# Two-layer decoder with attention, retention, cross-attention and mixture-of-experts feed-forward

A Trainium2 kernel in Tile, and a series of changes to it. Each change is traced through the code, then its result is given.

The kernel keeps 2048 token rows in SBUF as `xs`, 16 tiles of 128 rows, and runs layer 0 (`attention`, a `cross` stage, capacity-limited experts) and then layer 1 (`retention`, a second `cross` stage, experts in 23 blocks of 256 slots). TensorE multiplies into PSUM banks, mostly with operands split into a high and a low part; VectorE, ScalarE and GpSimd normalise and split between them, VectorE and ScalarE evacuate, and DMAs move rows between SBUF and DRAM. `slot_lists` gives each expert slot a token to gather and a row to scatter to, and the scatter in `results` adds expert outputs to rows that `stored` wrote earlier. In layer 1, `together` interleaves `chunk` and `group` generators in rounds: each running generator advances to its next `yield`, and then new ones start. Dependencies are tracked per tile in the order in which the code issues the accesses, and each tag's slots are reused once earlier tiles have been fully accessed.

## The inputs

The reference program's inputs, by name, type and shape:

~~~text
x: float32 [2, 1024, 256]
ctx_1024: float32 [2, 64, 256]
mask_1x1xSxS2_bk0: bool [1, 1, 1024, 64]
mask_Bx1x1xS2_bf1: bool [2, 1, 1, 64]
L0_attn_Wq: float32 [256, 256]
L0_attn_Wk: float32 [256, 256]
L0_attn_Wv: float32 [256, 256]
L0_attn_Wo: float32 [256, 256]
L0_attn_quadrant_weights: float32 [4]
L0_xattn_Wq: float32 [256, 256]
L0_xattn_bq: float32 [256]
L0_xattn_Wk: float32 [256, 256]
L0_xattn_bk: float32 [256]
L0_xattn_Wv: float32 [256, 256]
L0_xattn_bv: float32 [256]
L0_xattn_Wo: float32 [256, 256]
L0_xattn_bo: float32 [256]
L0_ffn_router_weight: float32 [8, 256]
L0_ffn_ff_pre_act_weight: float32 [8, 1024, 256]
L0_ffn_gate_weight: float32 [8, 1024, 256]
L0_ffn_ff_post_act_weight: float32 [8, 256, 1024]
L1_attn_WQ: float32 [16, 16, 256]
L1_attn_WK: float32 [16, 16, 256]
L1_attn_WV: float32 [16, 16, 256]
L1_attn_WO: float32 [256, 256]
L1_attn_gamma: float32 [256]
L1_attn_beta: float32 [256]
L1_xattn_Wq: float32 [256, 256]
L1_xattn_bq: float32 [256]
L1_xattn_Wk: float32 [256, 256]
L1_xattn_bk: float32 [256]
L1_xattn_Wv: float32 [256, 256]
L1_xattn_bv: float32 [256]
L1_xattn_Wo: float32 [256, 256]
L1_xattn_bo: float32 [256]
L1_ffn_gate_w: float32 [256, 8]
L1_ffn_gate_b: float32 [8]
L1_ffn_w1: float32 [8, 256, 1024]
L1_ffn_b1: float32 [8, 1024]
L1_ffn_w2: float32 [8, 1024, 256]
L1_ffn_b2: float32 [8, 256]
~~~

## The kernel

This version passes the check below. Parts that the changes do not touch are left out, as marked.

~~~python
from contextlib import ExitStack
import numpy as np
import concourse.bass as bass
import concourse.tile as tile
from concourse import mybir
from concourse._compat import with_exitstack
F32 = mybir.dt.float32
BF16 = mybir.dt.bfloat16
FR = mybir.dt.float32r
I32 = mybir.dt.int32
U8 = mybir.dt.uint8
AF = mybir.ActivationFunctionType
ALU = mybir.AluOpType
AX = mybir.AxisListType
PSUM = bass.MemoryType.PSUM
DRAM = bass.MemoryType.DRAM
P = 128
B, S, D = 2, 1024, 256
H, DH = 16, 16
S2 = 64
NT = B * S // P
TB = S // P
KD = D // P
E, FF = 8, 1024
NF = FF // P
CAP = 640
CT = CAP // P
FC = E * CAP
BLK = 256
NB = 23
EPS_LN = 1e-5
EPS_W = 1.1920929e-07
def _columns(*widths):
    at, n = {}, 0
    for name, w in widths:
        at[name] = (n, n + w)
        n += w
    return at, n
_PACK, NPACK = _columns(
    ("ident", 128), ("idx", 8), ("rev", 8), ("hi", 128), ("blk8", 8), ("half", 2),
    ("iota", 128), ("pid", 1), ("spare", 1), ("who", 32),
)
_DECAY, NDECAY = _columns(("bmd", 256), ("dec", 2), ("odd", 2))
def constants():
    p = np.arange(P)
    packed = np.zeros((P, NPACK), np.float32)
    decay = np.zeros((P, NDECAY), np.float32)
    def put(name, a):
        c, at = (packed, _PACK) if name in _PACK else (decay, _DECAY)
        lo, hi = at[name]
        c[:, lo:hi] = np.asarray(a).reshape(P, hi - lo)
    put("ident", np.eye(P))
    gamma = 1.0 - 2.0 ** (-5.0 - np.arange(H, dtype=np.float64))
    row = gamma[np.arange(2)[None, :] * 8 + p[:, None] // DH]
    put("dec", row**P)
    same = (p[:, None] // DH) == (p[None, :] // DH)
    put("bmd", same[:, None, :] * (row**P)[:, :, None])
    put("odd", np.stack([p // DH % 2 == 0, p // DH % 2 == 1], 1))
    put("idx", np.broadcast_to(np.arange(8), (P, 8)))
    put("rev", np.broadcast_to(8 - np.arange(8), (P, 8)))
    put("hi", p[None, :] > p[:, None])
    put("iota", np.broadcast_to(p, (P, P)))
    put("pid", p)
    put("spare", B * S + p)
    put("who", np.broadcast_to(1 + np.arange(NT) * P + p[:, None, None], (P, 2, NT)))
    put("blk8", (p[:, None] // 16) == np.arange(8)[None, :])
    put("half", (p[:, None] // 64) == np.arange(2)[None, :])
    angle = (np.float32(10.0) ** (np.float32(-4.0) * (np.arange(0, DH, 2, dtype=np.float32) / np.float32(DH)))).astype(np.float32)
    na = (np.arange(S, dtype=np.float32)[:, None] * angle[None, :]).astype(np.float64)
    cs, sn = np.cos(na), np.sin(na)
    grow = gamma[None, :] ** p[:, None]
    decay2 = np.stack([grow, 1.0 / grow], 1)
    def turned(t):
        t = t.reshape(TB, P, 1, 1, DH) * decay2[None, :, :, :, None]
        return t.reshape(TB, P, 2 * D)
    turn = np.stack([turned(np.repeat(cs, 2, 1)), turned(np.stack([-sn, sn], -1).reshape(S, DH))], 2)
    turn = turn.reshape(TB * P, 4 * D).astype(np.float32)
    digits = np.array([d << (27 - 3 * n) for n in range(10) for d in range(8)], np.int32)
    return packed, decay, turn, np.ascontiguousarray(np.broadcast_to(digits, (P, 80)))
@with_exitstack
def decoder(ctx: ExitStack, tc: tile.TileContext, a: dict, out: bass.AP):
    nc = tc.nc
    V, A, G, T = nc.vector, nc.scalar, nc.gpsimd, nc.tensor
    cp = ctx.enter_context(tc.tile_pool(name="cp", bufs=1))
    wts = ctx.enter_context(tc.tile_pool(name="wts", bufs=1))
    nrm = ctx.enter_context(tc.tile_pool(name="nrm", bufs=4))
    dr = ctx.enter_context(tc.tile_pool(name="dr", bufs=1, space=DRAM))
    banks = {}
    def psum(name):
        return banks["pool"].tile([P, 512], F32, tag="sm", name=name)
    xall = cp.tile([P, NT, D], F32, name="xall")
    xs = [xall[:, i, :] for i in range(NT)]
    pack = cp.tile([P, NPACK], F32, tag="pack", name="pack")
    nc.scalar.dma_start(pack, a["pack"])
    def load_x(i, n):
        nc.sync.dma_start(
            xall[:, i : i + n, :], a["x"][i * P : (i + n) * P, :].rearrange("(t p) d -> p t d", p=P)
        )
    def const(name):
        lo, hi = _PACK[name]
        return pack[:, lo:hi]
    ident = const("ident")
    def weight(name, tag, pool=None):
        tag = tag if pool else {"wq": "w0", "wk": "w1", "wv": "w0", "wo": "w1"}[tag]
        w = (pool or wts).tile([P, KD, D], F32, tag=tag, name=name, bufs=8 if pool else None)
        nc.sync.dma_start(w, a[name].rearrange("(k p) n -> p k n", p=P))
        return w
    def column(name, n=KD):
        w = cp.tile([P, n], F32, tag=name, name=name)
        nc.scalar.dma_start(w, a[name])
        return w
    def spread(name, n):
        w = cp.tile([P, n], F32, tag=name, name=name)
        nc.scalar.dma_start(w, a[name].partition_broadcast(P))
        return w
    mhalf = cp.tile([P, H], F32, tag="mhalf", name="mhalf")
    G.memset(mhalf, -0.5)
    def layernorm(i, pool, tag, name):
        st = nrm.tile([P, 6], F32, tag="st", name=f"st_{name}")
        V.bn_stats(st, xs[i])
        mv = nrm.tile([P, 2], F32, tag="mv", name=f"mv_{name}")
        V.bn_aggr(mv, st)
        rs = nrm.tile([P, 1], F32, tag="rs", name=f"rs_{name}")
        G.tensor_scalar_add(rs, mv[:, 1:2], EPS_LN)
        G.tensor_tensor(rs, rs, mhalf[:, 0:1], ALU.pow)
        xn = pool.tile([P, D], F32, tag=tag, name=f"xn_{name}")
        V.tensor_scalar(xn, xs[i], mv[:, 0:1], rs, ALU.subtract, ALU.mult)
        return xn
    def normalised(tiles, pool, tag, name):
        n = len(tiles)
        mv = nrm.tile([P, n, 2], F32, tag="mv", name=f"mv_{name}")
        for j, i in enumerate(tiles):
            st = nrm.tile([P, 6], F32, tag="st", name=f"st_{name}_{i}")
            V.bn_stats(st, xs[i])
            V.bn_aggr(mv[:, j, :], st)
        rs = nrm.tile([P, n], F32, tag="rs", name=f"rs_{name}")
        G.tensor_scalar_add(rs, mv[:, :, 1], EPS_LN)
        G.tensor_tensor(rs, rs, mhalf[:, 0:n], ALU.pow)
        for j, i in enumerate(tiles):
            xn = pool.tile([P, D], F32, tag=tag, name=f"xn_{name}_{i}", bufs=2 if tag == "xc" else 3)
            V.tensor_scalar(xn, xs[i], mv[:, j, 0:1], rs[:, j : j + 1], ALU.subtract, ALU.mult)
            yield i, xn
    def split(pool, tag, src, name, bufs=None, rounder=None, taker=None):
        shape = list(src.shape)
        hi = pool.tile(shape, FR, tag=f"{tag}h", name=f"{name}h", bufs=bufs)
        lo = pool.tile(shape, FR, tag=f"{tag}l", name=f"{name}l", bufs=bufs)
        (rounder or A.copy)(hi, src)
        (taker or V).tensor_tensor(lo, src, hi.bitcast(F32), ALU.subtract)
        return hi, lo
    def halved(b, name, xtp):
        hi = xtp.tile([P, KD, S], FR, tag="xh", name=f"xh_{name}_{b}", bufs=1)
        lo = xtp.tile([P, KD, S], FR, tag="xl", name=f"xl_{name}_{b}", bufs=1)
# ... lines 153 to 163 left out
    def product(out_, l, r, n=KD):
        todo = [(u, v, k) for u, v in ((1, 0), (0, 1), (0, 0)) for k in range(n)]
        for i, (u, v, k) in enumerate(todo):
            T.matmul(out_, l(u, k), r(v, k), start=i == 0, stop=i == len(todo) - 1)
    def attention():
        with ExitStack() as st:
            big = st.enter_context(tc.tile_pool(name="big", bufs=3, space=PSUM))
            acc = st.enter_context(tc.tile_pool(name="acc", bufs=1, space=PSUM))
            sm = st.enter_context(tc.tile_pool(name="sm", bufs=4, space=PSUM))
            banks["pool"] = sm
            sp = st.enter_context(tc.tile_pool(name="at1", bufs=1))
            s2 = st.enter_context(tc.tile_pool(name="at2", bufs=2))
# ... lines 176 to 180 left out
            id16 = sp.tile([P, P], BF16, name="id16")
            V.tensor_copy(id16, ident)
            def mixed_keys():
                qm = sp.tile([P, 1], F32, name="qm")
                V.tensor_reduce(qm, qw, AX.X, ALU.max, negate=True)
                qe = sp.tile([P, 4], F32, name="qe")
                A.activation(qe, qw, AF.Exp, bias=qm)
                qs_ = sp.tile([P, 1], F32, name="qs")
# ... lines 189 to 191 left out
                wkm = sp.tile([P, KD, D], F32, name="wkm")
# ... lines 193 to 195 left out
                for r in range(2):
                    mix = s2.tile([P, KD * H, hh], F32, name=f"mix{r}", tag="mix")
# ... lines 198 to 203 left out
            NS = 6 * DH
            stacks = []
            for r in range(3):
                q = [sp.tile([NS + 3, 4, 512], BF16, name=f"qstack{r}_{n}") for n in range(2)]
                k = sp.tile([NS + 3, 4, S], BF16, name=f"kstack{r}")
# ... lines 209 to 212 left out
            def project(b, m, side):
                w, order = ((wq, (0, 0, 0, 1, 1, 2)), (wk, (0, 1, 2, 0, 1, 0)))[side]
                pc = s2.tile([P, 3, S], BF16, tag=f"pc{side}", bufs=2, name=f"pc{side}_{b}_{m}")
                for n in range(2):
# ... lines 217 to 222 left out
                    r1 = s2.tile([P, 512], F32, tag="r1", name=f"r1_{b}_{m}_{side}_{n}")
# ... lines 224 to 232 left out
                away = dr.tile([3, P, S], BF16, name=f"away{side}_{b}_{m}")
# ... lines 234 to 247 left out
            def values(b):
                vg = []
                for g in range(4):
                    v = s2.tile([P, TB, 4, 32], F32, tag="vg", name=f"vg{b}_{g}", bufs=5)
# ... lines 252 to 267 left out
            def maxima(u, i):
                t, n, j = i // 8, i // 4 % 2, i % 4
                if i % 32 == 0:
                    shifts[u] = s2.tile([P, 4, 4, 2], F32, tag="mx", name=f"mx{u}_{t}")
# ... lines 272 to 280 left out
            def shift(u, n):
                neg = s2.tile([P, 16], F32, tag="neg", name=f"neg{u}_{n}")
# ... lines 283 to 285 left out
                parts = s2.tile([P, 3, 16], BF16, tag="np", name=f"np{u}_{n}")
# ... lines 287 to 290 left out
                ps = sm.tile([48, P], BF16, tag="sm", name=f"psh{u}_{n}")
                T.transpose(ps, parts.rearrange("p r x -> p (r x)"), id16)
                sh = s2.tile([48, P], BF16, tag="sh", name=f"sh{u}_{n}")
                A.copy(sh, ps)
                away = dr.tile([3, 4, 512], BF16, name=f"shift{u}_{n}")
# ... lines 296 to 299 left out
            def ahead(n):
                for _ in range(min(n, len(queue))):
                    maxima(*queue.pop(0))
            post, prep = [], []
            def step():
                for work in (post, prep):
                    while work:
                        if next(work[0], work) is not work:
                            break
                        work.pop(0)
            def weigh(u, n, o, kt, es):
                b, g = units[u]
                for j in range(4):
                    T.matmul(
                        o[32 * j : 32 * j + 32, :], vals[b][g][:, kt, j, :], es[j],
                        start=kt == 0, stop=kt == TB - 1,
                    )
                if kt == TB - 1:
                    osb = s2.tile([P, 512], F32, tag="osb", name=f"osb{u}_{n}")
                    A.copy(osb, o)
                    post.append(normalise(u, n, osb))
            def normalise(u, n, osb):
                b, g = units[u]
                if g == 0 and n == 0:
                    on[b] = s2.tile([P, TB, H, DH], F32, tag="on", name=f"on{b}", bufs=1)
# ... lines 325 to 327 left out
                rd = s2.tile([P, 4, 4], F32, tag="rd", name=f"rd{u}_{n}")
# ... lines 329 to 350 left out
            def attend(u, n):
                b, g = units[u]
                qs, ks = stacks[u % 3]
                o = acc.tile([P, 512], F32, tag="acc", name=f"o{u}_{n}")
                for kt in range(TB):
                    es = []
                    for j in range(4):
                        sc = big.tile([P, 512], F32, tag="big", name=f"sc{u}_{kt}_{j}_{n}")
# ... lines 359 to 361 left out
                        e = s2.tile([P, 512], F32, tag="es", name=f"es{u}_{kt}_{j}_{n}", bufs=8)
# ... lines 363 to 371 left out
            def finished(g):
                try:
                    while True:
                        next(g)
                except StopIteration as end:
                    return end.value
            def all_of(*gens):
                for g in gens:
                    for _ in g:
                        pass
# ... lines 382 to 393 left out
            def second_row():
                xT[1] = yield from halved(1, "at", sp)
                for m in range(2):
                    for side in range(2):
                        yield from project(1, m, side)
                        yield
# ... lines 400 to 408 left out
    def cross(st, pre, mask_of):
        sp = st.enter_context(tc.tile_pool(name=f"{pre}1", bufs=1))
        s2 = st.enter_context(tc.tile_pool(name=f"{pre}2", bufs=2))
# ... lines 412 to 421 left out
        kT = sp.tile([P, KD, P], F32, name=f"{pre}kT")
# ... lines 423 to 431 left out
        for b in range(B):
            kk = s2.tile([P, 2, 8, S2], F32, tag="at", name=f"{pre}kk{b}", bufs=4)
# ... lines 434 to 445 left out
            vs = s2.tile([P, D], F32, tag="vs", name=f"{pre}vs{b}")
            V.tensor_tensor(vs, ps[:, 0:D], bv, ALU.add)
            vv = sp.tile([P, 8, 2, DH], F32, name=f"{pre}vb{b}")
# ... lines 449 to 453 left out
        def group(b, n, after):
            tiles = [b * TB + 2 * n + tt for tt in range(2)]
            name = f"{pre}{b}_{n}"
            xh = s2.tile([P, KD, 2 * P], FR, tag="xh", name=f"xh{name}", bufs=1)
            xl = s2.tile([P, KD, 2 * P], FR, tag="xl", name=f"xl{name}", bufs=1)
# ... lines 459 to 469 left out
            qT = s2.tile([P, 2, 2 * P], F32, tag="qT", name=f"qT{name}", bufs=1)
# ... lines 471 to 480 left out
            for tt in range(2):
                tok = slice(tt * P, (tt + 1) * P)
                nm = f"{name}_{tt}"
                at = s2.tile([P, H, S2], F32, tag="at", name=f"at{nm}", bufs=4)
                mx = s2.tile([P, H], F32, tag="mx", name=f"mx{nm}")
# ... lines 486 to 498 left out
                sm_ = s2.tile([P, H], F32, tag="sum", name=f"sum{nm}")
# ... lines 500 to 505 left out
            aT = s2.tile([P, 8, 2 * P], F32, tag="aT", name=f"aT{name}", bufs=1)
# ... lines 507 to 515 left out
            oT = s2.tile([P, 2, 2 * P], F32, tag="oT", name=f"oT{name}", bufs=1)
# ... lines 517 to 536 left out
    def mask0(pool):
        raw = pool.tile([P, TB, S2], U8, name="mask0r")
        nc.scalar.dma_start(raw, a["mask0"].rearrange("(t p) s -> p t s", p=P))
        off = pool.tile([P, TB, S2], U8, name="mask0o")
        V.tensor_scalar(off, raw, 0.0, None, ALU.is_equal)
        low = pool.tile([P, 1], F32, name="mask0l")
        V.memset(low, -1000.0)
        def masked(sc, qp, kb, m, tok, b, t):
            product(sc, lambda r, _: qp[r][:, m, tok], lambda r, _: kb[r][:, m, :], 1)
            V.copy_predicated(
                sc.rearrange("p (h s) -> p h s", s=S2), off[:, t].unsqueeze(1).to_broadcast([P, 8, S2]),
                low.unsqueeze(2).to_broadcast([P, 8, S2]),
            )
        return masked
    def mask1(pool):
        raw = pool.tile([1, B, S2], U8, name="mask1r")
        nc.scalar.dma_start(raw, a["mask1"].rearrange("(o b s) -> o b s", o=1, b=B))
        mk = pool.tile([1, B, S2], F32, name="mask1m")
        V.tensor_copy(mk, raw)
        row = pool.tile([1, B, 8, S2], FR, name="mask1n")
        for h in range(8):
            V.tensor_scalar(row[:, :, h], mk, -1.0, 2.0**100, ALU.add, ALU.mult)
        one = pool.tile([1, P], FR, name="mask1one")
        V.tensor_copy(one, const("who")[0:1, 0:1].to_broadcast([1, P]))
        def masked(sc, qp, kb, m, tok, b, t):
            T.matmul(sc, one, row[:, b].rearrange("p h s -> p (h s)"), start=True, stop=False)
            for u, v in ((1, 0), (0, 1), (0, 0)):
                T.matmul(sc, qp[u][:, m, tok], kb[v][:, m, :], start=False, stop=(u, v) == (0, 0))
        return masked
    def together(rounds):
        rounds, running = iter(rounds), []
        while True:
            new = next(rounds, None)
            if new is None and not running:
                return
            running = [r for r in running if next(r, running) is not running]
            for r in new or ():
                if next(r, running) is not running:
                    running.append(r)
    def bc8(m):
        return m.unsqueeze(2).to_broadcast([P, NT, E])
    def e8(name):
        lo, hi = _PACK[name]
        return pack[:, lo:hi].unsqueeze(1).to_broadcast([P, NT, E])
    def router(pool, pre, rw):
        lg = pool.tile([P, NT, E], F32, name=f"{pre}lg")
        rows = dr.tile([B * S, D], F32, name=f"{pre}rows")
        def score(tiles):
            xns = list(normalised(tiles, nrm, "xr", f"{pre}{tiles[0]}"))
            for i, xn in xns:
                nc.sync.dma_start(rows[i * P : (i + 1) * P, :], xn)
            yield
            xTs = []
            for i, xn in xns:
                ps = psum(f"{pre}pl{i}")
                for k in range(KD):
                    T.transpose(ps[:, k * P : (k + 1) * P], xn[:, k * P : (k + 1) * P], ident)
                xT = nrm.tile([P, KD, P], F32, tag="xT", name=f"{pre}xT{i}", bufs=2)
                A.copy(xT, ps[:, 0:D].rearrange("p (k n) -> p k n", k=KD))
                xTs.append(xT)
            yield
            for (i, _), xT in zip(xns, xTs):
                ps = psum(f"{pre}lg{i}")[:, 0:E]
                for k in range(KD):
                    T.matmul(ps, xT[:, k, :], rw[:, k, :], start=k == 0, stop=k == KD - 1)
                A.copy(lg[:, i, :], ps)
        return score, lg, rows
    def top2(pool, lg, name):
        def small(tag, n=E):
            return pool.tile([P, NT, n] if n > 1 else [P, NT], F32, name=f"{name}{tag}")
        m = small("m", 1)
        V.reduce_max(m, lg, AX.X)
        pr = small("p")
        V.tensor_tensor(pr, lg, bc8(m), ALU.subtract)
        A.activation(pr, pr, AF.Exp)
        s = small("s", 1)
        V.reduce_sum(s, pr, AX.X)
        V.reciprocal(s, s)
        V.tensor_tensor(pr, pr, bc8(s), ALU.mult)
        hots = []
        ws = pool.tile([P, 2, NT], F32, name=f"{name}w")
        for r in range(2):
            V.reduce_max(ws[:, r], pr, AX.X)
            hot = small(f"h{r}")
            V.tensor_tensor(hot, pr, bc8(ws[:, r]), ALU.is_equal)
            V.tensor_tensor(hot, hot, e8("rev"), ALU.mult)
            f = small(f"f{r}", 1)
            V.reduce_max(f, hot, AX.X)
            V.tensor_tensor(hot, hot, bc8(f), ALU.is_equal)
            if r == 0:
                rest = small("rest")
                V.scalar_tensor_tensor(rest, hot, -2.0, pr, ALU.mult, ALU.add)
                pr = rest
            hots.append(hot)
        over_sum(pool, ws, f"{name}o")
        return hots, ws
    def over_sum(pool, ws, name):
        tot = pool.tile([P, NT], F32, name=f"{name}tot")
        V.tensor_tensor(tot, ws[:, 0], ws[:, 1], ALU.add)
        V.tensor_scalar(tot, tot, EPS_W, None, ALU.max)
        V.reciprocal(tot, tot)
        V.tensor_tensor(ws, ws, tot.unsqueeze(1).to_broadcast([P, 2, NT]), ALU.mult)
    def before(pool, m, name):
# ... lines 640 to 643 left out
        c = [pool.tile([P, NT, E], F32, name=f"{name}c{n}") for n in range(2)]
# ... lines 645 to 655 left out
    def chosen(pool, hots, table, name):
        out_ = pool.tile([P, 2, NT], F32, name=name)
        for r in range(2):
            t = pool.tile([P, NT, E], F32, name=f"{name}t{r}")
            V.tensor_tensor(t, hots[r], table, ALU.mult)
            V.reduce_sum(out_[:, r], t, AX.X)
        return out_
    def slot_lists(pool, keep, slot, ws, groups, name):
        si = pool.tile([P, 2 * NT], I32, name=f"{name}si")
        V.tensor_copy(si, slot.rearrange("p r i -> p (r i)"))
        at = pool.tile([P, 2, 2 * NT], I32, name=f"{name}at")
        V.tensor_scalar(at[:, 0], si, 7, None, ALU.logical_shift_right)
        V.tensor_scalar(at[:, 1], si, 127, None, ALU.bitwise_and)
        af = pool.tile([P, 2, 2 * NT], F32, name=f"{name}af")
        V.tensor_copy(af, at)
        shape = [P, 2 * NT, groups]
        col = pool.tile(shape, F32, name=f"{name}col")
        V.tensor_tensor(
            col, const("iota")[:, 0:groups].unsqueeze(1).to_broadcast(shape),
            af[:, 0].unsqueeze(2).to_broadcast(shape), ALU.is_equal,
        )
        vals = pool.tile([P, 2 * NT, 2, groups], F32, name=f"{name}vals")
        V.tensor_tensor(vals[:, :, 0], col, const("who").unsqueeze(2).to_broadcast(shape), ALU.mult)
        G.tensor_tensor(
            vals[:, :, 1], col, ws.rearrange("p r i -> p (r i)").unsqueeze(2).to_broadcast(shape), ALU.mult
        )
        ps = psum(f"{name}pls")[:, 0 : 2 * groups]
        for n in range(2 * NT):
            row = pool.tile([P, P], F32, tag=f"{name}row", name=f"{name}row{n}", bufs=8)
            V.tensor_scalar(row, const("iota"), af[:, 1, n : n + 1], None, ALU.is_equal)
            T.matmul(
                ps, row, vals[:, n].rearrange("p v g -> p (v g)"), start=n == 0, stop=n == 2 * NT - 1
            )
        w = keep.tile([P, groups], F32, name=f"{name}w")
        A.copy(w, ps[:, groups : 2 * groups])
        who = pool.tile([P, groups], F32, name=f"{name}who")
        V.tensor_scalar(who, ps[:, 0:groups], -1.0, 0.0, ALU.add, ALU.max)
        none = pool.tile([P, groups], F32, name=f"{name}none")
        V.tensor_scalar(none, ps[:, 0:groups], 0.0, const("spare"), ALU.is_equal, ALU.mult)
        tok = keep.tile([P, groups], I32, name=f"{name}tok")
        V.tensor_copy(tok, who)
        dst = keep.tile([P, groups], I32, name=f"{name}dst")
        V.tensor_tensor(dst, who, none, ALU.add)
        return tok, dst, w
    def gathered(pool, rows, tok, groups, name, bufs=2):
        n = len(groups)
        hi = pool.tile([P, KD, n * P], FR, tag="xh", name=f"xh{name}", bufs=bufs)
        lo = pool.tile([P, KD, n * P], FR, tag="xl", name=f"xl{name}", bufs=bufs)
        for j, g in enumerate(groups):
            xe = pool.tile([P, D], F32, tag="xe", name=f"xe{name}_{j}", bufs=6)
            G.indirect_dma_start(
                out=xe, out_offset=None, in_=rows,
                in_offset=bass.IndirectOffsetOnAxis(ap=tok[:, g : g + 1], axis=0),
            )
            ps = psum(f"pxe{name}_{j}")[:, 0:D].rearrange("p (k n) -> p k n", k=KD)
            for k in range(KD):
                T.transpose(ps[:, k, :], xe[:, k * P : (k + 1) * P], ident)
            cols = slice(j * P, (j + 1) * P)
            A.copy(hi[:, :, cols], ps)
            V.tensor_tensor(lo[:, :, cols], ps, hi[:, :, cols].bitcast(F32), ALU.subtract)
        return hi, lo
    def results(pool, sums, ps, w, dst, g, name):
        ye = pool.tile([P, D], F32, tag="ye", name=f"ye{name}", bufs=4)
        A.activation(ye, ps, AF.Copy, scale=w[:, g : g + 1])
        G.indirect_dma_start(
            out=sums, out_offset=bass.IndirectOffsetOnAxis(ap=dst[:, g : g + 1], axis=0),
            in_=ye, in_offset=None, compute_op=ALU.add,
        )
    def stored(i, sums):
        nc.sync.dma_start(sums[i * P : (i + 1) * P, :], xs[i])
    sums0 = dr.tile([(NT + 1) * P, D], F32, name="sums0")
    def clear_spare():
        with tc.tile_pool(name="clr", bufs=1) as pool:
            zero = pool.tile([P, D], F32, name="zero")
            G.memset(zero, 0.0)
            for sums in (sums0, out):
                nc.sync.dma_start(sums[NT * P :, :], zero)
    def reloaded(i):
        nc.sync.dma_start(xs[i], sums0[i * P : (i + 1) * P, :])
    def capacity_lists(rp, keep_pool, lg):
        hots, ws = top2(rp, lg, "mo")
        we = rp.tile([P, NT, E], F32, name="we")
        tmp = rp.tile([P, NT, E], F32, name="wtmp")
# ... lines 739 to 743 left out
        digits = rp.tile([P, 10, 8], I32, name="digits")
        nc.sync.dma_start(digits, a["digits"].rearrange("p (n d) -> p n d", d=8))
        found = [rp.tile([P, 8, E], F32, name=f"found{n}") for n in range(2)]
        V.memset(found[0][:, 0], 0.0)
        r2 = rp
        for n in range(10):
            f, g = found[n % 2], found[(n + 1) % 2]
            cand = rp.tile([P, 7, E], I32, tag="cand", name=f"cand{n}", bufs=2)
# ... lines 752 to 756 left out
            for h in range(2):
                half = slice(h * NT // 2, (h + 1) * NT // 2)
                ge = rp.tile([P, NT // 2, 7, E], BF16, tag="ge", name=f"ge{n}_{h}", bufs=2)
# ... lines 760 to 775 left out
        keep = rp.tile([P, NT, E], BF16, name="keep")
        V.tensor_tensor(keep, we, least, ALU.is_gt)
        same = rp.tile([P, NT, E], BF16, name="same")
# ... lines 779 to 782 left out
        left = rp.tile([P, E], F32, name="left")
# ... lines 784 to 788 left out
        row = rp.tile([P, NT, E], F32, name="row")
# ... lines 790 to 798 left out
    def expert_weights(e, which):
        out_ = []
        for name, tag, axis in which:
            src = a[name][e].rearrange("(k p) n -> p k n", p=P)
            halves = []
            for h in range(2):
                part = src[:, :, h * 512 : (h + 1) * 512] if axis else src[:, 4 * h : 4 * h + 4, :]
                w = ffw.tile([P, part.shape[1], part.shape[2]], F32, tag="raw", name=f"{name}{e}_{h}", bufs=4)
# ... lines 807 to 810 left out
    def capacity_experts(rows, tok, dst, w):
        s2 = ffw
        NH = CAP // 2
        for e in range(E):
# ... lines 815 to 818 left out
            hh = s2.tile([P, NF, CAP], FR, tag="hh", name=f"hh{e}", bufs=1)
            hl = s2.tile([P, NF, CAP], FR, tag="hl", name=f"hl{e}", bufs=1)
            for f in range(NF):
                h, fo = divmod(f, 4)
                for n in range(2):
                    cols = slice(n * NH, (n + 1) * NH)
                    ps = [psum(f"ph{e}_{f}_{n}_{m}") for m in range(2)]
                    for m, w_ in enumerate((wg, wp)):
                        product(
                            ps[m][:, 0:NH], lambda r, k: w_[h][r][:, k, fo * P : (fo + 1) * P],
                            lambda r, k: (xh, xl)[r][:, k, cols],
                        )
                    sg = s2.tile([P, NH], F32, tag="sg", name=f"sg{e}_{f}_{n}", bufs=3)
# ... lines 832 to 835 left out
            for c in range(CT):
                ps = psum(f"pye{e}_{c}")
                product(
                    ps[:, 0:D], lambda r, f: (hh, hl)[r][:, f, c * P : (c + 1) * P],
                    lambda r, f: wo[f // 4][r][:, f % 4, :], NF,
                )
                results(s2, sums0, ps[:, 0:D], w, dst, e * CT + c, f"m{e}_{c}")
    def rsqrt(pool, va, n, name):
        y = pool.tile([P, n], F32, tag="rsy", name=f"rsy{name}")
        yi = y.bitcast(I32)
        V.tensor_scalar(yi, va.bitcast(I32), 1, None, ALU.logical_shift_right)
        V.tensor_scalar(yi, yi, -1.0, float(0x5F3759DF), ALU.mult, ALU.add)
        t = pool.tile([P, n], F32, tag="rst", name=f"rst{name}")
        for _ in range(4):
            V.tensor_tensor(t, y, y, ALU.mult)
            V.scalar_tensor_tensor(t, t, -0.5, va, ALU.mult, ALU.mult)
            V.scalar_tensor_tensor(y, t, 1.5, y, ALU.add, ALU.mult)
        return y
    def retention(st, ready):
        if True:
            sp = st.enter_context(tc.tile_pool(name="re1", bufs=1))
            s2 = st.enter_context(tc.tile_pool(name="re2", bufs=2))
            wqk = [sp.tile([P, KD, 2 * D], FR, name=f"wqk{r}") for r in range(2)]
# ... lines 859 to 868 left out
            for k in range(KD):
                bk = sp.tile([P, P], F32, tag="betk", name=f"betk{k}", bufs=2)
                V.tensor_copy(bk, bet[:, k : k + 1].to_broadcast([P, P]))
                T.matmul(ps[:, 0:D], bk, wo_[:, k, :], start=k == 0, stop=k == KD - 1)
            offset = sp.tile([P, D], F32, name="r_offset")
# ... lines 874 to 878 left out
            tables = sp.tile([P, NDECAY], F32, name="tables")
            nc.scalar.dma_start(tables, a["decay"])
            def const(name):
                lo, hi = _DECAY[name]
                return tables[:, lo:hi]
            bmd = const("bmd").rearrange("p (m n) -> p m n", m=2)
            pairs_ = []
            for n in range(4):
                m = sp.tile([P, 8, 2, 32], F32, name=f"veo{n}")
                G.memset(m, 0.0)
                pairs_.append(m)
            states = [sp.tile([P, 2, P], F32, name=f"state{b}") for b in range(B)]
            parts, count = {}, [0]
            def prepare(tiles):
                for i in tiles:
                    ready(i)
                for i, xn in normalised(tiles, nrm, "xn", f"re{tiles[0]}"):
                    ps = psum(f"pxT_re{i}")[:, 0:D].rearrange("p (k n) -> p k n", k=KD)
                    for k in range(KD):
                        T.transpose(ps[:, k, :], xn[:, k * P : (k + 1) * P], ident)
                    parts[i] = split(s2, "rx", ps, f"rx{i}", bufs=4)
                    G.tensor_tensor(xs[i], xs[i], offset, ALU.add)
            def chunk(b, c, turn):
# ... lines 902 to 904 left out
                S_ = states[b]
# ... lines 906 to 909 left out
                vs = s2.tile([P, D], F32, tag="vs", name=f"vs{name}")
# ... lines 911 to 917 left out
                ra = s2.tile([P, 2 * D], F32, tag="ra", name=f"ra{name}")
                rb = s2.tile([P, 2 * H, DH // 2, 2], F32, tag="rb", name=f"rb{name}", bufs=1)
# ... lines 920 to 930 left out
                kT = s2.tile([P, 2, P], F32, tag="kT", name=f"kT{name}")
                A.copy(kT, pt[:, 1])
                qe = s2.tile([P, 2, 2, P], F32, tag="qe", name=f"qe{name}")
                for r in range(2):
                    A.activation(qe[:, :, r, :], pt[:, 0], AF.Copy, scale=const("odd")[:, r : r + 1])
                if c > 0:
                    qT = s2.tile([P, 2, P], F32, tag="qT", name=f"qT{name}")
                    V.tensor_copy(qT, pt[:, 0])
                    Sm = s2.tile([P, 2, P], F32, tag="Sm", name=f"Sm{name}")
# ... lines 940 to 956 left out
                for hf in range(2):
                    sd = s2.tile([P, 2, 2, 2, P], F32, tag="sd", name=f"sd{name}_{hf}", bufs=3)
# ... lines 959 to 986 left out
                rT = s2.tile([P, 2, P], F32, tag="rT", name=f"rT{name}")
                A.copy(rT, ro)
                yield
                pn = psum(f"pn{name}")[:, 0:D]
                for m in range(2):
                    T.transpose(pn[:, m * P : (m + 1) * P], rT[:, m, :], ident)
                p3 = pn.rearrange("p (h c) -> p h c", c=DH)
                mu = s2.tile([P, H], F32, tag="mu", name=f"mu{name}")
                V.reduce_sum(mu, p3, AX.X)
                V.tensor_scalar(mu, mu, 1.0 / DH, None, ALU.mult)
                rn = s2.tile([P, H, DH], F32, tag="rn", name=f"rn{name}")
                V.tensor_tensor(rn, p3, mu.unsqueeze(2).to_broadcast([P, H, DH]), ALU.subtract)
                sq = s2.tile([P, H, DH], F32, tag="sq", name=f"sq{name}")
                A.activation(sq, rn, AF.Square)
                va = s2.tile([P, H], F32, tag="va", name=f"va{name}")
# ... lines 1002 to 1004 left out
                G.tensor_tensor(rn, rn, rs.unsqueeze(2).to_broadcast([P, H, DH]), ALU.mult)
                yield
                pr = psum(f"prn{name}")[:, 0:D].rearrange("p (k n) -> p k n", k=KD)
                for k in range(KD):
# ... lines 1009 to 1012 left out
                py = psum(f"py{name}")[:, 0:D]
                product(py, lambda r, k: rp[r][:, k, :], lambda r, k: wo[r][:, k, :])
                V.tensor_tensor(xs[i], xs[i], py, ALU.add)
            def steps():
                for c0 in range(0, TB, 2):
                    for b in range(B):
                        prepare([b * TB + c0 + n for n in range(2)])
                    for c in range(c0, c0 + 2):
                        turn = s2.tile([P, 4 * D], F32, tag="turn", name=f"turn{c}")
                        nc.sync.dma_start(turn, a["turn"][c * P : (c + 1) * P, :])
                        for b in range(B):
                            yield chunk(b, c, turn)
            return steps()
    def block_lists(rp, keep_pool, lg):
        gb = spread("L1_ffn_gate_b", E)
        b2 = rp.tile([E, D], F32, name="b2")
        nc.sync.dma_start(b2, a["L1_ffn_b2"])
        V.tensor_tensor(lg, lg, gb.unsqueeze(1).to_broadcast([P, NT, E]), ALU.add)
        hots, ws = top2(rp, lg, "de")
        took = rp.tile([P, NT, E], BF16, name="took")
        V.tensor_tensor(took, hots[0], hots[1], ALU.add)
        pos, total = before(rp, took, "took")
        n = rp.tile([P, E], I32, name="nblk")
        V.tensor_scalar(n, total, float(BLK - 1), None, ALU.add)
        V.tensor_scalar(n, n, 8, None, ALU.logical_shift_right)
        upto = [rp.tile([P, E], F32, name=f"upto{r}") for r in range(2)]
        V.tensor_copy(upto[0], n)
        for r, d in enumerate((1, 2, 4)):
            u, v = upto[r % 2], upto[(r + 1) % 2]
            V.tensor_copy(v[:, 0:d], u[:, 0:d])
            V.tensor_tensor(v[:, d:], u[:, d:], u[:, : E - d], ALU.add)
        start = rp.tile([P, E], F32, name="start")
        V.memset(start[:, 0:1], 0.0)
        V.tensor_scalar(start[:, 1:], upto[1][:, : E - 1], float(BLK), None, ALU.mult)
        V.tensor_tensor(pos, pos, start.unsqueeze(1).to_broadcast([P, NT, E]), ALU.add)
        slot = chosen(rp, hots, pos, "dslot")
        le = rp.tile([P, NB, E], F32, name="le")
        V.tensor_tensor(
            le, upto[1].unsqueeze(1).to_broadcast([P, NB, E]),
            const("iota")[:, 0:NB].unsqueeze(2).to_broadcast([P, NB, E]), ALU.is_le,
        )
        ex = rp.tile([P, NB], F32, name="ex")
        V.reduce_sum(ex, le, AX.X)
        V.tensor_scalar(ex, ex, float(E - 1), float(P), ALU.min, ALU.mult)
        wrow = keep_pool.tile([P, NB], I32, name="wrow")
        V.tensor_scalar(wrow, ex, const("pid"), None, ALU.add)
        cw = rp.tile([P, NT, E], F32, name="cw")
        tmp = rp.tile([P, NT, E], F32, name="ctmp")
        V.tensor_tensor(cw, hots[0], bc8(ws[:, 0]), ALU.mult)
        V.tensor_tensor(tmp, hots[1], bc8(ws[:, 1]), ALU.mult)
        V.tensor_tensor(cw, cw, tmp, ALU.add)
        lists = slot_lists(rp, keep_pool, slot, ws, 2 * NB, "de")
        for i in range(0, NT, 4):
            ps = psum(f"pcw{i}")
            for j in range(4):
                T.transpose(ps[0:E, j * P : (j + 1) * P], cw[:, i + j, :], ident)
            ct = rp.tile([E, 512], F32, tag="ct", name=f"ct{i}", bufs=2)
            A.copy(ct, ps[0:E, :])
            for j in range(4):
                pb = psum(f"pb{i}_{j}")
                T.matmul(pb[:, 0:D], ct[:, j * P : (j + 1) * P], b2, start=True, stop=True)
                V.tensor_tensor(xs[i + j], xs[i + j], pb[:, 0:D], ALU.add)
                stored(i + j, out)
        return lists, wrow
    def block_experts(rows, lists, wrow):
        tok, dst, w = lists
        raws, w1s, w2s, xqs, hps = {}, {}, {}, {}, {}
        def fetch(q):
            pair = []
            for n, cols in ((1, 2 * FF + NF), (2, 2 * FF)):
                raw = ffw.tile([P, cols], F32, tag=f"raw{n}", name=f"raw{n}_{q}", bufs=2)
                G.indirect_dma_start(
                    out=raw, out_offset=None, in_=a[f"L1_ffn_w{n}"],
                    in_offset=bass.IndirectOffsetOnAxis(ap=wrow[:, q : q + 1], axis=0),
                )
                pair.append(raw)
            raws[q] = pair
        def both(tag, shape, q):
            return [ffw.tile(shape, FR, tag=f"{tag}{r}", name=f"{tag}{r}_{q}", bufs=2) for r in range(2)]
        def halve(two, src, at, copy):
            copy(two[0][at], src[at])
            V.tensor_tensor(two[1][at], src[at], two[0][at].bitcast(F32), ALU.subtract)
        def halve1(q, f):
            if f == 0:
                w1s[q] = both("w1", [P, KD, FF], q)
            src = raws[q][0][:, 0 : 2 * FF].rearrange("p (k n) -> p k n", k=KD)
            halve(w1s[q], src, (slice(None), slice(None), slice(f * P, (f + 2) * P)), A.copy)
        def halve2(q, f):
            if f == 0:
                w2s[q] = both("w2", [P, NF, D], q)
            src = raws[q][1].rearrange("p (k n) -> p k n", k=NF)
            halve(w2s[q], src, (slice(None), slice(f, f + 2)), V.tensor_copy)
        def second(q, c):
            ps = psum(f"pdy{q}_{c}")
            product(
                ps[:, 0:D], lambda r, f: hps[q][r][:, f, c * P : (c + 1) * P], lambda r, f: w2s[q][r][:, f, :], NF
            )
            results(ffw, out, ps[:, 0:D], w, dst, 2 * q + c, f"d{q}_{c}")
        def ready(q):
            xqs[q] = gathered(ffw, rows, tok, (2 * q, 2 * q + 1), f"d{q}")
        fetch(0)
        ready(0)
# ... lines 1115 to 1117 left out
        for q in range(NB):
# ... lines 1119 to 1123 left out
            for f in range(0, NF, 2):
                ps = psum(f"pdh{q}_{f}").rearrange("p (j n) -> p j n", j=2)
                hs = ffw.tile([P, 2, BLK], F32, tag="hs", name=f"hs{q}_{f}", bufs=3)
                for j in range(2):
                    product(
                        ps[:, j], lambda r, k: w1s[q][r][:, k, (f + j) * P : (f + j + 1) * P],
                        lambda r, k: xqs[q][r][:, k, :],
                    )
                for j in range(2):
# ... lines 1133 to 1144 left out
    def small_weight(name):
        w = cp.tile([P, KD, E], F32, name=f"w{name}")
        nc.sync.dma_start(w, a[name].rearrange("(k p) e -> p k e", p=P))
        return w
    attention()
    ctxT = cp.tile([P, KD, P], F32, tag="ctxT", name="ctxT")
    nc.scalar.dma_start(ctxT, a["ctxT"].rearrange("(k p) n -> p k n", p=P))
    ctx2 = cp.tile([P, KD, B, 2, S2], F32, tag="ctx2", name="ctx2")
    for r in range(2):
        G.tensor_copy(ctx2[:, :, :, r, :], ctxT.rearrange("p k (b s) -> p k b s", b=B))
    ones16 = cp.tile([P, P], BF16, name="ones16")
    G.memset(ones16, 1.0)
    hi16 = cp.tile([P, P], BF16, name="hi16")
    G.tensor_copy(hi16, const("hi"))
    clear_spare()
    banks["pool"] = ctx.enter_context(tc.tile_pool(name="banks", bufs=8, space=PSUM))
    with tc.tile_pool(name="lists0", bufs=1) as lp:
        score, lg, rows = router(lp, "mo", small_weight("L0_ffn_router"))
        def scored(tiles):
            for i in tiles:
                stored(i, sums0)
            yield from score(tiles)
        with ExitStack() as st:
            group = cross(st, "L0_xattn", mask0)
            together([group(b, n, scored)] for b in range(B) for n in range(TB // 2))
        with tc.tile_pool(name="rt0", bufs=1) as rp:
            lists = capacity_lists(rp, lp, lg)
        with tc.tile_pool(name="ffw0", bufs=2) as ffw:
            capacity_experts(rows, *lists)
    with tc.tile_pool(name="lists1", bufs=1) as lp:
        score, lg, rows = router(lp, "de", small_weight("L1_ffn_gate_w"))
        with ExitStack() as st:
            chunks = retention(st, reloaded)
            group = cross(st, "L1_xattn", mask1)
            def pieces():
                for r in range(2 * TB + 7):
                    new = [next(chunks)] if r < 2 * TB else []
                    q, b = divmod(r - 7, 4)
                    if q >= 0 and b < 2:
                        new.append(group(b, q, score))
                    yield new
            together(pieces())
        with tc.tile_pool(name="rt1", bufs=1) as rp:
            lists, wrow = block_lists(rp, lp, lg)
        with tc.tile_pool(name="ffw1", bufs=2) as ffw:
            block_experts(rows, lists, wrow)
def layout(inputs):
    n = {k: np.asarray(v) for k, v in inputs.items()}
    def cols(v):
        return v.reshape(-1, P).T
    arrays = {
        "x": n["x"].reshape(B * S, D),
        "ctxT": n["ctx_1024"].reshape(B * S2, D).T,
        "mask0": n["mask_1x1xSxS2_bk0"].reshape(S, S2),
        "mask1": n["mask_Bx1x1xS2_bf1"].reshape(B * S2),
        "quad": n["L0_attn_quadrant_weights"],
        "L0_ffn_router": n["L0_ffn_router_weight"].T,
        "L0_ffn_pre": n["L0_ffn_ff_pre_act_weight"].transpose(0, 2, 1),
        "L0_ffn_gate": n["L0_ffn_gate_weight"].transpose(0, 2, 1),
        "L0_ffn_post": n["L0_ffn_ff_post_act_weight"].transpose(0, 2, 1),
        "L1_attn_WO": n["L1_attn_WO"],
        "L1_attn_gamma": cols(n["L1_attn_gamma"]),
        "L1_attn_beta": cols(n["L1_attn_beta"]),
        "L1_ffn_w1": np.concatenate(
            (
                n["L1_ffn_w1"].reshape(E, KD, P, FF).transpose(0, 2, 1, 3).reshape(E * P, 2 * FF),
                n["L1_ffn_b1"].reshape(E, NF, P).transpose(0, 2, 1).reshape(E * P, NF),
            ),
            axis=1,
        ),
        "L1_ffn_w2": n["L1_ffn_w2"].reshape(E, NF, P, D).transpose(0, 2, 1, 3).reshape(E * P, 2 * FF),
    }
    arrays["pack"], arrays["decay"], arrays["turn"], arrays["digits"] = constants()
    for w in ("Wq", "Wk", "Wv", "Wo"):
        arrays[f"L0_attn_{w}"] = n[f"L0_attn_{w}"]
        arrays[f"L0_xattn_{w}"] = n[f"L0_xattn_{w}"].T
        arrays[f"L1_xattn_{w}"] = n[f"L1_xattn_{w}"]
    for w in ("WQ", "WK", "WV"):
        arrays[f"L1_attn_{w}"] = n[f"L1_attn_{w}"].reshape(D, D).T
    for pre in ("L0_xattn", "L1_xattn"):
        for w in ("bq", "bk"):
            arrays[f"{pre}_{w}"] = cols(n[f"{pre}_{w}"])
        for w in ("bv", "bo"):
            arrays[f"{pre}_{w}"] = n[f"{pre}_{w}"]
    for w in ("gate_w", "gate_b", "b2"):
        arrays[f"L1_ffn_{w}"] = n[f"L1_ffn_{w}"]
    return {k: np.ascontiguousarray(v) for k, v in arrays.items()}
def kernel(**inputs):
    import concourse.bacc as bacc
    from concourse.bass_utils import run_bass_kernel_spmd
    arrays = layout(inputs)
    nc = bacc.Bacc("TRN2", target_bir_lowering=False, num_devices=1)
    args = {
        k: nc.dram_tensor(f"in_{k}", v.shape, mybir.dt.from_np(v.dtype), kind="ExternalInput").ap()
        for k, v in arrays.items()
    }
    out = nc.dram_tensor("out_x", ((NT + 1) * P, D), F32, kind="ExternalOutput").ap()
# ... lines 1242 to 1244 left out
    return r.results[0]["out_x"][: B * S].reshape(B, S, D)
~~~

## The check

Each version is built for the chip and then run in the instruction-level simulator with its race detector on. The run must end, and the outputs must be finite and agree with the reference within bounds. A version can fail by a data race (a PSUM bank conflict among them), a semaphore race, a deadlock, NaN or inf, wrong values, a read of memory that it has not written, or a refusal by the build. The simulator fills memory that was never written with NaN and refuses most reads of bytes that still belong to an earlier tile. Tile gives a tile its slot at its first write; tiles of one tag take their slots in the order in which the code first writes them, while other ready work may be reordered; a deadlock over slots is found when the kernel is built.

## Change 1, to the kernel above

~~~diff
--- before.py
+++ after.py
@@ -846,7 +846,7 @@
         V.tensor_scalar(yi, va.bitcast(I32), 1, None, ALU.logical_shift_right)
         V.tensor_scalar(yi, yi, -1.0, float(0x5F3759DF), ALU.mult, ALU.add)
         t = pool.tile([P, n], F32, tag="rst", name=f"rst{name}")
-        for _ in range(4):
+        for _ in range(3):
             V.tensor_tensor(t, y, y, ALU.mult)
             V.scalar_tensor_tensor(t, t, -0.5, va, ALU.mult, ALU.mult)
             V.scalar_tensor_tensor(y, t, 1.5, y, ALU.add, ALU.mult)
@@ -1004,12 +1004,14 @@
                 rs = rsqrt(s2, va, H, name)
                 G.tensor_tensor(rn, rn, rs.unsqueeze(2).to_broadcast([P, H, DH]), ALU.mult)
                 yield
+                yield
                 pr = psum(f"prn{name}")[:, 0:D].rearrange("p (k n) -> p k n", k=KD)
                 for k in range(KD):
                     T.transpose(
                         pr[:, k, :], rn[:, 8 * k : 8 * k + 8, :].rearrange("p h c -> p (h c)"), ident
                     )
                 rp = split(s2, "rp", pr, f"rp{name}")
+                yield
                 py = psum(f"py{name}")[:, 0:D]
                 product(py, lambda r, k: rp[r][:, k, :], lambda r, k: wo[r][:, k, :])
                 V.tensor_tensor(xs[i], xs[i], py, ALU.add)
@@ -1177,9 +1179,9 @@
             chunks = retention(st, reloaded)
             group = cross(st, "L1_xattn", mask1)
             def pieces():
-                for r in range(2 * TB + 7):
+                for r in range(2 * TB + 9):
                     new = [next(chunks)] if r < 2 * TB else []
-                    q, b = divmod(r - 7, 4)
+                    q, b = divmod(r - 9, 4)
                     if q >= 0 and b < 2:
                         new.append(group(b, q, score))
                     yield new
~~~

The change runs three Newton steps instead of four in `rsqrt`, adds two `yield`s near the end of `chunk`, and starts each cross group two rounds later in `pieces`. Two things are to be checked: whether `chunk`'s last add into `xs[i]` is issued before `group` first reads that tile, and whether each `rn` has its last reader issued before the chunk two later writes its slot.

`pieces` starts one chunk per round, so chunk (b, 2q + 1) starts in round 4q + b + 2. The kernel above starts group (b, q) in round 4q + b + 7. `together` advances running generators before it starts new ones, so that kernel, being in order, finishes `chunk` within six segments. Two more `yield`s make at most eight, the eighth in round 4q + b + 9. `divmod(r - 9, 4)` starts the group in that round, in the loop after the advance. The add into `xs[i]` is issued first. The add and the group both move by two rounds, so their order is that of the kernel above wherever in `group` the read stands. The last group starts in round 22 of 25.

Chunk k starts in round k. Let segment s write `rn`, in round k + s - 1; its transposes now stand in segment s + 2, round k + s + 1. Chunk k + 2 writes the same slot in that round. `running` keeps start order, so chunk k's transposes come first. `rp`, filled in that same segment, is read by `product` in round k + s + 2, before chunk k + 2 fills its slot in round k + s + 3.

Three Newton steps take a 3.5 percent starting error to about 2e-3, 5e-6 and 4e-11, below fp32 rounding.

Verdict: it passes the check.

Result: the version passed the check.

## Change 2, on top of change 1

~~~diff
--- before.py
+++ after.py
@@ -1011,7 +1011,6 @@
                         pr[:, k, :], rn[:, 8 * k : 8 * k + 8, :].rearrange("p h c -> p (h c)"), ident
                     )
                 rp = split(s2, "rp", pr, f"rp{name}")
-                yield
                 py = psum(f"py{name}")[:, 0:D]
                 product(py, lambda r, k: rp[r][:, k, :], lambda r, k: wo[r][:, k, :])
                 V.tensor_tensor(xs[i], xs[i], py, ALU.add)
@@ -1025,6 +1024,7 @@
                         for b in range(B):
                             yield chunk(b, c, turn)
             return steps()
+    made1 = dr.tile([2 * B * S, D], F32, name="made1")
     def block_lists(rp, keep_pool, lg):
         gb = spread("L1_ffn_gate_b", E)
         b2 = rp.tile([E, D], F32, name="b2")
@@ -1074,7 +1074,6 @@
                 pb = psum(f"pb{i}_{j}")
                 T.matmul(pb[:, 0:D], ct[:, j * P : (j + 1) * P], b2, start=True, stop=True)
                 V.tensor_tensor(xs[i + j], xs[i + j], pb[:, 0:D], ALU.add)
-                stored(i + j, out)
         return lists, wrow
     def block_experts(rows, lists, wrow):
         tok, dst, w = lists
@@ -1109,7 +1108,7 @@
             product(
                 ps[:, 0:D], lambda r, f: hps[q][r][:, f, c * P : (c + 1) * P], lambda r, f: w2s[q][r][:, f, :], NF
             )
-            results(ffw, out, ps[:, 0:D], w, dst, 2 * q + c, f"d{q}_{c}")
+            results(ffw, made1, ps[:, 0:D], w, dst, 2 * q + c, f"d{q}_{c}")
         def ready(q):
             xqs[q] = gathered(ffw, rows, tok, (2 * q, 2 * q + 1), f"d{q}")
         fetch(0)
@@ -1179,9 +1178,9 @@
             chunks = retention(st, reloaded)
             group = cross(st, "L1_xattn", mask1)
             def pieces():
-                for r in range(2 * TB + 9):
+                for r in range(2 * TB + 8):
                     new = [next(chunks)] if r < 2 * TB else []
-                    q, b = divmod(r - 9, 4)
+                    q, b = divmod(r - 8, 4)
                     if q >= 0 and b < 2:
                         new.append(group(b, q, score))
                     yield new
~~~

The change drops the `yield` before `py`, starts cross groups one round earlier, sends `block_experts` results to a new DRAM tile `made1`, and removes `stored(i + j, out)`. Two things are to be checked: whether every row of `out` that `kernel` returns is written with the final sum, and whether the rows of `made1` that the accumulating scatter in `results` reads are written before it.

In the version it starts from, `stored(i + j, out)` copies `xs` into the rows of `out`, and `results(ffw, out, ...)` adds the expert rows to them. The diff deletes the first and points the second at `made1`. That name is new here and stands only in its declaration and that call, so no unchanged line can carry the sums back. `clear_spare` still writes `sums[NT * P :, :]`, rows 2048 to 2175, but `kernel` returns `[: B * S]`, rows 0 to 2047. Both writers of those rows are gone, so every returned element keeps the NaN fill. A chip would return whatever the buffer held.

`made1` has 4096 rows, and `dst` reaches at most 2048 + 127. `compute_op=ALU.add` reads each row before writing it, and nothing writes `made1` earlier, so the sums become NaN there. This second fault stays inside `made1`, which no other line reads; the check meets the unwritten `out`. The dropped `yield` and the earlier group start cancel.

Verdict: it produces NaN or inf.

Result: the version produced NaN or inf.

~~~text
output 0 (2, 1024, 256): relative error nan (under 2e-2 is asked for); farthest at (0, 0, 0): nan for -3.26363205909729; 524288 of 524288 elements are not finite
~~~

## Change 3, on top of change 1

~~~diff
--- before.py
+++ after.py
@@ -846,7 +846,7 @@
         V.tensor_scalar(yi, va.bitcast(I32), 1, None, ALU.logical_shift_right)
         V.tensor_scalar(yi, yi, -1.0, float(0x5F3759DF), ALU.mult, ALU.add)
         t = pool.tile([P, n], F32, tag="rst", name=f"rst{name}")
-        for _ in range(3):
+        for _ in range(4):
             V.tensor_tensor(t, y, y, ALU.mult)
             V.scalar_tensor_tensor(t, t, -0.5, va, ALU.mult, ALU.mult)
             V.scalar_tensor_tensor(y, t, 1.5, y, ALU.add, ALU.mult)
@@ -1003,7 +1003,6 @@
                 V.tensor_scalar(va, va, 1.0 / DH, EPS_LN, ALU.mult, ALU.add)
                 rs = rsqrt(s2, va, H, name)
                 G.tensor_tensor(rn, rn, rs.unsqueeze(2).to_broadcast([P, H, DH]), ALU.mult)
-                yield
                 yield
                 pr = psum(f"prn{name}")[:, 0:D].rearrange("p (k n) -> p k n", k=KD)
                 for k in range(KD):
~~~

The change puts `rsqrt` back to four Newton steps and removes one of the two consecutive `yield`s before `pr` in `chunk`, leaving `pieces` as it is. Two things are to be checked: whether `chunk`'s last add into `xs[i]` is issued before `group` first reads that tile, and whether `rn` and `rp`, two slots each, are fully read before a later chunk rewrites them.

In the version it starts from, chunk (b, 2q + 1) starts in round 4q + b + 2 and group (b, q) in round 4q + b + 9. `together` advances running generators before starting new ones, so that version, being in order, finishes `chunk` within eight segments. One `yield` less leaves at most seven, the seventh in round 4q + b + 8. The add into `xs[i]` is therefore issued at least a full round before the group's first segment. The tile of chunk (b, 2q) is finished two rounds earlier still.

Chunk k starts in round k; let segment s write `rn`, in round k + s - 1. Its transposes, in segment s + 1, are issued in round k + s. Chunk k + 2 writes that slot in round k + s + 1. `rp` is filled in round k + s and read by `product` in round k + s + 1, while chunk k + 2 fills that slot in round k + s + 2. Two slots of each suffice.

The fourth Newton step updates `t` and `y` in place and only refines the root.

Verdict: it passes the check.

Result: the version passed the check.

## Change 4, to the kernel above

~~~diff
--- before.py
+++ after.py
@@ -691,9 +691,10 @@
         who = pool.tile([P, groups], F32, name=f"{name}who")
         V.tensor_scalar(who, ps[:, 0:groups], -1.0, 0.0, ALU.add, ALU.max)
         none = pool.tile([P, groups], F32, name=f"{name}none")
-        V.tensor_scalar(none, ps[:, 0:groups], 0.0, const("spare"), ALU.is_equal, ALU.mult)
+        V.tensor_scalar(none, ps[:, 0:groups], 0.0, float(4 * B * S), ALU.is_equal, ALU.mult)
         tok = keep.tile([P, groups], I32, name=f"{name}tok")
         V.tensor_copy(tok, who)
+        V.tensor_scalar(tok, tok, B * S - 1, None, ALU.bitwise_and)
         dst = keep.tile([P, groups], I32, name=f"{name}dst")
         V.tensor_tensor(dst, who, none, ALU.add)
         return tok, dst, w
@@ -714,24 +715,28 @@
             A.copy(hi[:, :, cols], ps)
             V.tensor_tensor(lo[:, :, cols], ps, hi[:, :, cols].bitcast(F32), ALU.subtract)
         return hi, lo
-    def results(pool, sums, ps, w, dst, g, name):
+    def results(pool, made, ps, w, dst, g, name):
         ye = pool.tile([P, D], F32, tag="ye", name=f"ye{name}", bufs=4)
         A.activation(ye, ps, AF.Copy, scale=w[:, g : g + 1])
         G.indirect_dma_start(
-            out=sums, out_offset=bass.IndirectOffsetOnAxis(ap=dst[:, g : g + 1], axis=0),
-            in_=ye, in_offset=None, compute_op=ALU.add,
+            out=made, out_offset=bass.IndirectOffsetOnAxis(ap=dst[:, g : g + 1], axis=0),
+            in_=ye, in_offset=None, bounds_check=2 * B * S - 1, oob_is_err=False,
         )
-    def stored(i, sums):
-        nc.sync.dma_start(sums[i * P : (i + 1) * P, :], xs[i])
-    sums0 = dr.tile([(NT + 1) * P, D], F32, name="sums0")
-    def clear_spare():
+    def add_results(pool, made, i):
+        y = pool.tile([P, 2, D], F32, tag="yy", name=f"yy{i}", bufs=2)
+        nc.sync.dma_start(
+            y, made.rearrange("(r t) d -> t r d", r=2)[i * P : (i + 1) * P]
+        )
+        V.tensor_tensor(xs[i], xs[i], y[:, 0], ALU.add)
+        V.tensor_tensor(xs[i], xs[i], y[:, 1], ALU.add)
+    made0 = dr.tile([2 * B * S, D], F32, name="made0")
+    def clear_made():
         with tc.tile_pool(name="clr", bufs=1) as pool:
-            zero = pool.tile([P, D], F32, name="zero")
+            zero = pool.tile([P, 4 * D], F32, name="zero")
             G.memset(zero, 0.0)
-            for sums in (sums0, out):
-                nc.sync.dma_start(sums[NT * P :, :], zero)
-    def reloaded(i):
-        nc.sync.dma_start(xs[i], sums0[i * P : (i + 1) * P, :])
+            z = made0.rearrange("(p n) d -> p (n d)", p=P)
+            for n in range(2 * NT // 4):
+                nc.sync.dma_start(z[:, n * 4 * D : (n + 1) * 4 * D], zero)
     def capacity_lists(rp, keep_pool, lg):
         hots, ws = top2(rp, lg, "mo")
         we = rp.tile([P, NT, E], F32, name="we")
@@ -839,7 +844,7 @@
                     ps[:, 0:D], lambda r, f: (hh, hl)[r][:, f, c * P : (c + 1) * P],
                     lambda r, f: wo[f // 4][r][:, f % 4, :], NF,
                 )
-                results(s2, sums0, ps[:, 0:D], w, dst, e * CT + c, f"m{e}_{c}")
+                results(s2, made0, ps[:, 0:D], w, dst, e * CT + c, f"m{e}_{c}")
     def rsqrt(pool, va, n, name):
         y = pool.tile([P, n], F32, tag="rsy", name=f"rsy{name}")
         yi = y.bitcast(I32)
@@ -1023,6 +1028,7 @@
                         for b in range(B):
                             yield chunk(b, c, turn)
             return steps()
+    made1 = dr.tile([2 * B * S, D], F32, name="made1")
     def block_lists(rp, keep_pool, lg):
         gb = spread("L1_ffn_gate_b", E)
         b2 = rp.tile([E, D], F32, name="b2")
@@ -1072,7 +1078,6 @@
                 pb = psum(f"pb{i}_{j}")
                 T.matmul(pb[:, 0:D], ct[:, j * P : (j + 1) * P], b2, start=True, stop=True)
                 V.tensor_tensor(xs[i + j], xs[i + j], pb[:, 0:D], ALU.add)
-                stored(i + j, out)
         return lists, wrow
     def block_experts(rows, lists, wrow):
         tok, dst, w = lists
@@ -1107,7 +1112,7 @@
             product(
                 ps[:, 0:D], lambda r, f: hps[q][r][:, f, c * P : (c + 1) * P], lambda r, f: w2s[q][r][:, f, :], NF
             )
-            results(ffw, out, ps[:, 0:D], w, dst, 2 * q + c, f"d{q}_{c}")
+            results(ffw, made1, ps[:, 0:D], w, dst, 2 * q + c, f"d{q}_{c}")
         def ready(q):
             xqs[q] = gathered(ffw, rows, tok, (2 * q, 2 * q + 1), f"d{q}")
         fetch(0)
@@ -1156,17 +1161,13 @@
     G.memset(ones16, 1.0)
     hi16 = cp.tile([P, P], BF16, name="hi16")
     G.tensor_copy(hi16, const("hi"))
-    clear_spare()
+    clear_made()
     banks["pool"] = ctx.enter_context(tc.tile_pool(name="banks", bufs=8, space=PSUM))
     with tc.tile_pool(name="lists0", bufs=1) as lp:
         score, lg, rows = router(lp, "mo", small_weight("L0_ffn_router"))
-        def scored(tiles):
-            for i in tiles:
-                stored(i, sums0)
-            yield from score(tiles)
         with ExitStack() as st:
             group = cross(st, "L0_xattn", mask0)
-            together([group(b, n, scored)] for b in range(B) for n in range(TB // 2))
+            together([group(b, n, score)] for b in range(B) for n in range(TB // 2))
         with tc.tile_pool(name="rt0", bufs=1) as rp:
             lists = capacity_lists(rp, lp, lg)
         with tc.tile_pool(name="ffw0", bufs=2) as ffw:
@@ -1174,7 +1175,7 @@
     with tc.tile_pool(name="lists1", bufs=1) as lp:
         score, lg, rows = router(lp, "de", small_weight("L1_ffn_gate_w"))
         with ExitStack() as st:
-            chunks = retention(st, reloaded)
+            chunks = retention(st, lambda i: add_results(lp, made0, i))
             group = cross(st, "L1_xattn", mask1)
             def pieces():
                 for r in range(2 * TB + 7):
@@ -1188,6 +1189,9 @@
             lists, wrow = block_lists(rp, lp, lg)
         with tc.tile_pool(name="ffw1", bufs=2) as ffw:
             block_experts(rows, lists, wrow)
+            for i in range(NT):
+                add_results(ffw, made1, i)
+                nc.sync.dma_start(out[i * P : (i + 1) * P, :], xs[i])
 def layout(inputs):
     n = {k: np.asarray(v) for k, v in inputs.items()}
     def cols(v):
@@ -1238,8 +1242,8 @@
         k: nc.dram_tensor(f"in_{k}", v.shape, mybir.dt.from_np(v.dtype), kind="ExternalInput").ap()
         for k, v in arrays.items()
     }
-    out = nc.dram_tensor("out_x", ((NT + 1) * P, D), F32, kind="ExternalOutput").ap()
+    out = nc.dram_tensor("out_x", (B * S, D), F32, kind="ExternalOutput").ap()
     with tile.TileContext(nc) as tc:
         decoder(tc, args, out)
     r = run_bass_kernel_spmd(nc, [{f"in_{k}": v for k, v in arrays.items()}], core_ids=[0])
-    return r.results[0]["out_x"][: B * S].reshape(B, S, D)
+    return r.results[0]["out_x"].reshape(B, S, D)
~~~

The change replaces the accumulating scatter into `sums0` and `out` with plain bounds-checked scatters into `made0` and `made1`, whose two halves `add_results` adds to `xs`. Two things are to be checked: whether the numbers that `who` supplies to `dst` give a token's two choices separate rows, one in each half, and whether every row of `made1` that `add_results` reads has been written.

`who` is broadcast over its axis of length 2, so both choices of a token carry 1 + 128·i + p. `slot_lists` subtracts 1, and `dst` is 0 to 2047 for either choice. Empty slots get 8192, which `bounds_check=2 * B * S - 1` drops. A token's two choices therefore name the same row, and rows 2048 to 4095 are named by none.

In layer 0, `clear_made` has zeroed `made0`, so the later plain scatter replaces the earlier one and `add_results` adds one choice and a zero. That loses a term but stays finite, so the kernel runs on.

`clear_made` takes its `z` from `made0` only, and `made1`, a name of this diff, is written only through `results` in `block_experts`. After the 23 blocks its upper half is still NaN fill. `add_results(ffw, made1, 0)` loads rows 0 to 127 into `y[:, 0]` and rows 2048 to 2175 into `y[:, 1]`. Half of what that DMA reads was never written. A chip would add whatever those rows held instead.

Verdict: it produces NaN or inf.

Result: the version produced NaN or inf.

~~~text
NonfiniteError: made1_72 has 32768 nan elements, 50%
~~~
